# First full raw-Bass version of the fused cross-attention and mixture-of-experts block, with five hand-synchronised engine programs

A Trainium2 kernel in raw Bass, reviewed for correctness before it was run.

## The reference

~~~python
import numpy as np
import jax
import jax.numpy as jnp
def _softmax(x, axis=-1):
    return jax.nn.softmax(x, axis=axis)
def _gelu(x):
    return jax.nn.gelu(x, approximate=True)
def _silu(x):
    return jax.nn.silu(x)
def _sigmoid(x):
    return jax.nn.sigmoid(x)
def _layernorm(x, axis=-1, eps=1e-05):
    m = jnp.mean(x, axis=axis, keepdims=True)
    v = jnp.var(x, axis=axis, keepdims=True)
    return (x - m) / jnp.sqrt(v + eps)
def _scatter_add(tgt, idx, src, axis=0):
    return tgt.at[idx].add(src)
def _segment_sum(src, seg, n):
    return jax.ops.segment_sum(src, seg, n)
kernel_name = 'mk_xattn_ffn_d1_seqx_r8_facbec'
def setup_inputs(seed: int=0):
    np.random.seed(seed)
    _w = jnp.asarray
    def _rec_inputs():
        import jax
        import jax.numpy as jnp
        _rk = jax.random.key(seed)
        x = 0.0003765 + 1 * jax.random.normal(jax.random.fold_in(_rk, 1), (4, 256, 128), jnp.float32)
        _lenS = 256 - jax.random.randint(jax.random.fold_in(_rk, 7), (4,), 0, max(1, 256 // 4) + 1, jnp.int32)
        _lenS2 = 512 - jax.random.randint(jax.random.fold_in(_rk, 8), (4,), 0, max(1, 512 // 4) + 1, jnp.int32)
        _ctx_1024P = jax.random.normal(jax.random.fold_in(_rk, 11), (4, 16, 128), jnp.float32)
        _ctx_1024c = jax.random.dirichlet(jax.random.fold_in(_rk, 511), 0.3 * jnp.ones((16,), jnp.float32), (4, 512))
        _ctx_1024t = jnp.einsum('bsk,bkd->bsd', _ctx_1024c, _ctx_1024P)
        _ctx_1024t = _ctx_1024t * jax.lax.rsqrt(jnp.mean(jnp.square(_ctx_1024t)) + 1e-12) * 0.953939
        ctx_1024 = -0.000292821 + 1.00034 * (_ctx_1024t + 0.3 * jax.random.normal(jax.random.fold_in(_rk, 611), (4, 512, 128), jnp.float32))
        _validS = jnp.arange(256)[None, :] < _lenS[:, None]
        _validS2 = jnp.arange(512)[None, :] < _lenS2[:, None]
        _causal = jnp.tril(jnp.ones((256, 256), dtype=bool))
        mask_Bx1xSxS2_ik1 = jnp.where(jnp.broadcast_to(_validS2[:, None, None, :], (4, 1, 256, 512)), 1, 0).astype(jnp.int32)
        return (x, ctx_1024, mask_Bx1xSxS2_ik1)
    x, ctx_1024, mask_Bx1xSxS2_ik1 = _rec_inputs()
    def _L0_xattn_setup():
        import jax, jax.numpy as jnp
        import numpy as np
        HEADS = 16
        key = jax.random.key(seed)
        k1, k2, k3, k4, k5, k6 = jax.random.split(key, 6)
        N, L, E = (2, 256, 128)
        return {'values': jax.random.normal(k1, (N, L, E), dtype=jnp.float32), 'key': jax.random.normal(k2, (N, L, E), dtype=jnp.float32), 'query': jax.random.normal(k3, (N, L, E), dtype=jnp.float32), 'mask': jax.random.randint(k4, (N, 1, L, L), 0, 2, dtype=jnp.int32), 'W_out': jax.random.normal(k5, (E, E), dtype=jnp.float32) / np.sqrt(E), 'b_out': jax.random.normal(k6, (E,), dtype=jnp.float32) * 0.01}
    _L0_xattn_all = _L0_xattn_setup()
    _L0_xattn_in = {k: v for k, v in _L0_xattn_all.items() if k in ('W_out', 'b_out')}
    del _L0_xattn_all
    def _L0_ffn_setup():
        import jax, jax.numpy as jnp
        import numpy as np
        DIM = 128
        INTER = 256
        E = 8
        TOPK = 2
        ROUTE_SCALE = 1.0
        def _mlp(x, w1, w2, w3):
            h = jax.nn.silu(x @ w1.T) * (x @ w3.T)
            return h @ w2.T
        key = jax.random.key(seed)
        ks = jax.random.split(key, 10)
        s_in = 0.02
        return {'x': jax.random.normal(ks[0], (4, 256, DIM), dtype=jnp.float32), 'gate_w': jax.random.normal(ks[1], (E, DIM), dtype=jnp.float32) * s_in, 'gate_bias': jax.random.normal(ks[2], (E,), dtype=jnp.float32) * 0.01, 'w1': jax.random.normal(ks[3], (E, INTER, DIM), dtype=jnp.float32) * s_in, 'w2': jax.random.normal(ks[4], (E, DIM, INTER), dtype=jnp.float32) * s_in, 'w3': jax.random.normal(ks[5], (E, INTER, DIM), dtype=jnp.float32) * s_in, 'sw1': jax.random.normal(ks[6], (INTER, DIM), dtype=jnp.float32) * s_in, 'sw2': jax.random.normal(ks[7], (DIM, INTER), dtype=jnp.float32) * s_in, 'sw3': jax.random.normal(ks[8], (INTER, DIM), dtype=jnp.float32) * s_in}
    _L0_ffn_all = _L0_ffn_setup()
    _L0_ffn_in = {k: v for k, v in _L0_ffn_all.items() if k in ('gate_w', 'gate_bias', 'w1', 'w2', 'w3', 'sw1', 'sw2', 'sw3')}
    del _L0_ffn_all
    return {'x': x, 'ctx_1024': ctx_1024, 'mask_Bx1xSxS2_ik1': mask_Bx1xSxS2_ik1, 'L0_xattn_W_out': _L0_xattn_in['W_out'], 'L0_xattn_b_out': _L0_xattn_in['b_out'], 'L0_ffn_gate_w': _L0_ffn_in['gate_w'], 'L0_ffn_gate_bias': _L0_ffn_in['gate_bias'], 'L0_ffn_w1': _L0_ffn_in['w1'], 'L0_ffn_w2': _L0_ffn_in['w2'], 'L0_ffn_w3': _L0_ffn_in['w3'], 'L0_ffn_sw1': _L0_ffn_in['sw1'], 'L0_ffn_sw2': _L0_ffn_in['sw2'], 'L0_ffn_sw3': _L0_ffn_in['sw3']}
def reference(x, ctx_1024, mask_Bx1xSxS2_ik1, L0_xattn_W_out, L0_xattn_b_out, L0_ffn_gate_w, L0_ffn_gate_bias, L0_ffn_w1, L0_ffn_w2, L0_ffn_w3, L0_ffn_sw1, L0_ffn_sw2, L0_ffn_sw3):
    import jax
    import jax.numpy as jnp
    def _L0_xattn_ref(values, key, query, mask, W_out, b_out):
        import jax, jax.numpy as jnp
        import numpy as np
        HEADS = 16
        N, Lq, E = query.shape
        Lk = key.shape[1]
        H = HEADS
        D = E // H
        q = query.reshape(N, Lq, H, D)
        k = key.reshape(N, Lk, H, D)
        v = values.reshape(N, Lk, H, D)
        energy = jnp.einsum('nqhd,nkhd->nhqk', q, k)
        energy = jnp.where(mask == 0, jnp.float32(-1e+20), energy)
        attn = jax.nn.softmax(energy / np.float32(np.sqrt(D)), axis=3)
        out = jnp.einsum('nhqk,nkhd->nqhd', attn, v).reshape(N, Lq, H * D)
        return out @ W_out.T + b_out
    def _L0_ffn_ref(x, gate_w, gate_bias, w1, w2, w3, sw1, sw2, sw3):
        import jax, jax.numpy as jnp
        import numpy as np
        DIM = 128
        INTER = 256
        E = 8
        TOPK = 2
        ROUTE_SCALE = 1.0
        def _mlp(x, w1, w2, w3):
            h = jax.nn.silu(x @ w1.T) * (x @ w3.T)
            return h @ w2.T
        shape = x.shape
        xt = x.reshape(-1, DIM)
        T = xt.shape[0]
        logits = xt @ gate_w.T
        scores = jax.nn.softmax(logits.astype(jnp.float32), axis=-1)
        original_scores = scores
        biased = scores + gate_bias
        _, indices = jax.lax.top_k(biased, TOPK)
        weights = jnp.take_along_axis(original_scores, indices, axis=1)
        weights = (weights * ROUTE_SCALE).astype(x.dtype)
        combine = (jax.nn.one_hot(indices, E, dtype=weights.dtype) * weights[..., None]).sum(axis=1)
        y = jnp.zeros_like(xt)
        for e in range(E):
            y = y + _mlp(xt, w1[e], w2[e], w3[e]) * combine[:, e:e + 1]
        z = _mlp(xt, sw1, sw2, sw3)
        return (y + z).reshape(shape)
    x = x + _L0_xattn_ref(ctx_1024, ctx_1024, _layernorm(x, axis=-1), mask_Bx1xSxS2_ik1, L0_xattn_W_out, L0_xattn_b_out)
    x = x + _L0_ffn_ref(_layernorm(x, axis=-1), L0_ffn_gate_w, L0_ffn_gate_bias, L0_ffn_w1, L0_ffn_w2, L0_ffn_w3, L0_ffn_sw1, L0_ffn_sw2, L0_ffn_sw3)
    return x
_drawn_inputs = setup_inputs
def setup_inputs(seed=0):
    import zlib
    import numpy as np
    out = dict(_drawn_inputs(seed))
    spreads = {}
    factors = {'L0_xattn_b_out': 5.72,
     'L0_ffn_gate_w': 8.0,
     'L0_ffn_gate_bias': 8.0,
     'L0_ffn_w1': 8.0,
     'L0_ffn_w2': 8.0,
     'L0_ffn_w3': 8.0,
     'L0_ffn_sw1': 8.0,
     'L0_ffn_sw2': 8.0,
     'L0_ffn_sw3': 8.0}
    for name, (base, spread) in spreads.items():
        noise = np.random.default_rng([zlib.crc32(name.encode()), seed]).standard_normal(out[name].shape)
        drawn = base * np.exp(spread * noise) if base else spread * noise
        out[name] = jnp.asarray(drawn.astype(out[name].dtype))
    for name, factor in factors.items():
        out[name] = (out[name] * factor).astype(out[name].dtype)
    return out
~~~

## The kernel

A first version; none has passed the check yet.

The kernel computes layernorm, 16-head masked cross-attention, the residual, a second layernorm, top-2 routing and nine MLPs (one shared, eight routed) in one launch. It splits fp32 queries and keys into three bf16 parts stacked along the contraction axis, and folds the row-max shift and the mask into the score matmuls. Max scores run two steps ahead of the exponentials. Layernorm, output projection and gate matmuls are threaded through one shared PSUM bank in a fixed order. The FFN then runs as 18 pipelined units while the routing weights go through a transpose and a DRAM broadcast.

~~~python
from contextlib import ExitStack
import numpy as np
import concourse.bass as bass
from concourse import mybir
F32 = mybir.dt.float32
BF16 = mybir.dt.bfloat16
I32 = mybir.dt.int32
U32 = mybir.dt.uint32
ALU = mybir.AluOpType
ACT = mybir.ActivationFunctionType
AX = mybir.AxisListType
P = 128
B, SQ, D, SK = 4, 256, 128, 512
HEADS, DH = 16, 8
GH = 4
GROUPS = HEADS // GH
STEPS = B * GROUPS
KT = SK // P
QT = SQ // P
TOK = B * SQ
TT = TOK // P
E, INTER, TOPK = 8, 256, 2
MT = INTER // P
HALF = 512
NHALF = TOK // HALF
EPS = 1e-5
MASKED = -99957650920014020608.0
SCALE = 1.0 / float(np.sqrt(DH))
LOWEST = -3.0e38
K_PARTS = [0, 0, 0, 1, 1, 2]
Q_PARTS = [0, 1, 2, 0, 1, 0]
SLOTS = len(K_PARTS)
SHIFT_ROW = 64
SUM_ROW = DH
C_ID, C_SEL, C_MEAN, C_ONE, C_LT = 0, P, 2 * P, 3 * P, 4 * P
C_W = 4 * P + E * E
def build(nc, xT, ctxT, ctx, mask, wo, gateT, gbias, ffn, cst, outT, comb, k_scr, q_scr):
    with ExitStack() as st:
        def sb(name, shape, dt=F32):
            return st.enter_context(nc.sbuf_tensor(name, shape, dt))
        def sem(name):
            return st.enter_context(nc.semaphore(name))
        cs = sb("cs", [P, C_W])
        ident = cs[:, C_ID:C_ID + P]
        sel = cs[:, C_SEL:C_SEL + P]
        mean_w = cs[:, C_MEAN:C_MEAN + P]
        ones = cs[:, C_ONE:C_ONE + P]
        lower = cs[:, C_LT:C_LT + E * E]
        identb = sb("identb", [P, 2, P], BF16)
        xt = sb("xt", [P, TOK])
        kT = sb("kT", [P, B, SK])
        vN = sb("vN", [P, B * KT, D])
        mask_i = sb("mask_i", [P, B * QT, SK], I32)
        mask_b = sb("mask_b", [P, B * QT, SK], BF16)
        wo_sb = sb("wo_sb", [P, GROUPS, D])
        gate_sb = sb("gate_sb", [P, E])
        gb_sb = sb("gb_sb", [P, E])
        k_part = sb("k_part", [P, 3, SK], BF16)
        q_part = sb("q_part", [P, 3, SQ], BF16)
        k_rest = sb("k_rest", [P, SK])
        q_rest = sb("q_rest", [P, SQ])
        k_st = [sb(f"k_st{i}", [P, HEADS, SK], BF16) for i in range(2)]
        q_st = [sb(f"q_st{i}", [P, HEADS, SQ], BF16) for i in range(2)]
        v_st = sb("v_st", [P, GROUPS, KT, GH, 32])
        junk = sb("junk", [P, SK], BF16)
        rmax = sb("rmax", [P, 2, QT, GH])
        s_rest = sb("s_rest", [P, QT, GH])
        s_part = sb("s_part", [P, 2, QT, 3, GH], BF16)
        s_row = sb("s_row", [3 * GH, 2, SQ], BF16)
        prob = [sb(f"prob{i}", [P, KT, GH, SQ]) for i in range(2)]
        pv_sb = sb("pv_sb", [P, SQ])
        rsum = sb("rsum", [P, SQ])
        o_n = sb("o_n", [P, GROUPS, SQ])
        dif = [sb(f"dif{i}", [P, SQ]) for i in range(2)]
        sq = [sb(f"sq{i}", [P, SQ]) for i in range(2)]
        vareps = [sb(f"vareps{i}", [P, QT]) for i in range(2)]
        rstd = [sb(f"rstd{i}", [P, QT]) for i in range(2)]
        diag = [sb(f"diag{i}", [P, QT, P]) for i in range(2)]
        mhalf = sb("mhalf", [P, QT])
        qn = sb("qn", [P, SQ])
        x1 = sb("x1", [P, TOK])
        xn2 = sb("xn2", [P, TOK])
        lg = sb("lg", [P, TT, E])
        r1 = sb("r1", [P, TT])
        ex = sb("ex", [P, TT, E])
        scr = sb("scr", [P, TT, E])
        bia = sb("bia", [P, TT, E])
        gtm = sb("gtm", [P, TT, E, E])
        eqm = sb("eqm", [P, TT, E, E])
        rank = sb("rank", [P, TT, E])
        cw = sb("cw", [P, E, TT])
        cwT = sb("cwT", [E * TT, P])
        cb = sb("cb", [P, 2, TOK])
        w_sb = [sb(f"w_sb{i}", [P, 3 * INTER]) for i in range(2)]
        sil = [sb(f"sil{i}", [P, MT, HALF]) for i in range(2)]
        gat = [sb(f"gat{i}", [P, MT, HALF]) for i in range(2)]
        ot = sb("ot", [P, TOK])
        ps = st.enter_context(nc.psum_tensor("ps", [P, 8, 512], F32))
        MAXB, PVB, MISC = 4, 6, 7
        H3 = [2, 6]
        YB = 4
        cst_in, x0_in, x_in, k0_in, k_in, v_in, m0_in, m_in, wo_in, gate_in = [
            sem(n) for n in "cst_in x0_in x_in k0_in k_in v_in m0_in m_in wo_in gate_in".split()]
        k_stacked = [sem(f"k_stacked{i}") for i in range(2)]
        q_stacked = [sem(f"q_stacked{i}") for i in range(2)]
        shift_in = [sem(f"shift_in{i}") for i in range(2)]
        k_out = sem("k_out")
        q_out = sem("q_out")
        stacks_zero = sem("stacks_zero")
        identb_ok = sem("identb_ok")
        v_placed = sem("v_placed")
        v_zero = sem("v_zero")
        mask_ok = sem("mask_ok")
        kp_chain = sem("kp_chain")
        kp_ok = sem("kp_ok")
        qp_chain = sem("qp_chain")
        qp_ok = sem("qp_ok")
        max_scored = sem("max_scored")
        max_taken = sem("max_taken")
        sp_chain = sem("sp_chain")
        sp_ok = sem("sp_ok")
        srow_ok = sem("srow_ok")
        scored = sem("scored")
        exp_ok = sem("exp_ok")
        pv_ok = sem("pv_ok")
        pv_copied = sem("pv_copied")
        sum_ok = sem("sum_ok")
        rsum_ok = sem("rsum_ok")
        on_ok = sem("on_ok")
        misc_written = sem("misc_written")
        misc_read = sem("misc_read")
        x1_ok = sem("x1_ok")
        dif_ok = [sem(f"dif_ok{i}") for i in range(2)]
        sq_ok = [sem(f"sq_ok{i}") for i in range(2)]
        var_ok = [sem(f"var_ok{i}") for i in range(2)]
        rstd_ok = [sem(f"rstd_ok{i}") for i in range(2)]
        diag_ok = [sem(f"diag_ok{i}") for i in range(2)]
        norm_ok = [sem(f"norm_ok{i}") for i in range(2)]
        lg_ok = sem("lg_ok")
        r_chain = sem("r_chain")
        ex_in = sem("ex_in")
        ex_ok = sem("ex_ok")
        cw_ok = sem("cw_ok")
        cwT_ps = sem("cwT_ps")
        cwT_ok = sem("cwT_ok")
        comb_out = sem("comb_out")
        cb_in = [sem(f"cb_in{i}") for i in range(2)]
        w_in = [sem(f"w_in{i}") for i in range(2)]
        h1_ok = sem("h1_ok")
        h3_ok = sem("h3_ok")
        sil_ok = sem("sil_ok")
        scaled_ok = sem("scaled_ok")
        gat_ok = sem("gat_ok")
        y_ok = sem("y_ok")
        ot_ok = sem("ot_ok")
        out_done = sem("out_done")
        def misc_ops(n, u):
            b, g = divmod(n, GROUPS)
            ops = [("shift", n + 1)] if u == 1 and n + 1 < STEPS else []
            if g == 0 and b + 1 < B:
                ops += {0: [("mean1", b + 1)], 1: [("var1", b + 1)], 3: [("bc1", b + 1)]}.get(u, [])
            if g == 0 and u == 2 and b:
                ops += [("wout", b - 1)]
            if g == 1 and b:
                ops += {0: [("mean2", b - 1)], 1: [("var2", b - 1)], 3: [("bc2", b - 1)]}.get(u, [])
            if g == 2 and u == 1 and b:
                ops += [("gate", b - 1)]
            return ops
        misc_all = [("mean1", 0), ("var1", 0), ("bc1", 0), ("shift", 0)]
        for n in range(STEPS):
            for u in range(KT):
                misc_all += misc_ops(n, u)
        misc_all += [(w, B - 1) for w in ("wout", "mean2", "var2", "bc2", "gate")]
        misc_at = {op: i for i, op in enumerate(misc_all)}
        UNITS = (E + 1) * NHALF
        block = st.enter_context(nc.Block())
        @block.sync
        def _(sp):
            sp.dma_start(xt[:, 0:SQ], xT[:, 0:SQ]).then_inc(x0_in, 16)
            sp.dma_start(cs[:], cst).then_inc(cst_in, 16)
            sp.dma_start(mask_i[:, 0:QT, :], mask[0:SQ].rearrange("(t p) k -> p t k", p=P)).then_inc(m0_in, 16)
            sp.dma_start(xt[:, SQ:], xT[:, SQ:]).then_inc(x_in, 16)
            def stack(b):
                i = b % 2
                if b >= 2:
                    sp.wait_ge(scored, KT * GROUPS * (b - 1))
                else:
                    sp.wait_ge(stacks_zero, 2 * (b + 1))
                sp.wait_ge(kp_ok, b + 1)
                sp.dma_start(k_scr[b].rearrange("r p k -> p r k"), k_part[:]).then_inc(k_out, 16)
                sp.wait_ge(k_out, 16 * (b + 1))
                for s, part in enumerate(K_PARTS):
                    sp.dma_start(k_st[i][DH * s:DH * s + DH, :, :],
                                 k_scr[b, part].rearrange("(h d) k -> d h k", d=DH)).then_inc(k_stacked[i], 16)
                sp.wait_ge(qp_ok, b + 1)
                sp.dma_start(q_scr[b].rearrange("r p q -> p r q"), q_part[:]).then_inc(q_out, 16)
                sp.wait_ge(q_out, 16 * (b + 1))
                for s, part in enumerate(Q_PARTS):
                    sp.dma_start(q_st[i][DH * s:DH * s + DH, :, :],
                                 q_scr[b, part].rearrange("(h d) q -> d h q", d=DH)).then_inc(q_stacked[i], 16)
            def shift(n):
                b, g = divmod(n, GROUPS)
                sp.wait_ge(srow_ok, n + 1)
                for r in range(3):
                    row = SHIFT_ROW + r
                    sp.dma_start(q_st[b % 2][row:row + 1, GH * g:GH * g + GH, :],
                                 s_row[GH * r:GH * r + GH, n % 2, :]).then_inc(shift_in[n % 2], 16)
            stack(0)
            shift(0)
            for n in range(STEPS):
                b, g = divmod(n, GROUPS)
                if g == 1 and b + 1 < B:
                    stack(b + 1)
                if n + 1 < STEPS:
                    shift(n + 1)
            for e in range(2):
                sp.dma_start(w_sb[e][:], ffn[e]).then_inc(w_in[e], 16)
            sp.wait_ge(cwT_ok, 1)
            sp.dma_start(comb.rearrange("e (t p) -> (e t) p", p=P), cwT[:]).then_inc(comb_out, 16)
            sp.wait_ge(comb_out, 16)
            for e in range(E):
                if e >= 2:
                    sp.wait_ge(scaled_ok, NHALF * (e - 1))
                sp.dma_start(cb[:, e % 2, :], comb[e:e + 1, :].broadcast_to([P, TOK])).then_inc(cb_in[e % 2], 16)
                if e + 2 < E + 1:
                    sp.wait_ge(y_ok, NHALF * (e + 1))
                    sp.dma_start(w_sb[e % 2][:], ffn[e + 2]).then_inc(w_in[e % 2], 16)
            for h in range(NHALF):
                sp.wait_ge(ot_ok, h + 1)
                sp.dma_start(outT[:, h * HALF:(h + 1) * HALF], ot[:, h * HALF:(h + 1) * HALF]).then_inc(out_done, 16)
            sp.wait_ge(out_done, 16 * NHALF)
        @block.scalar
        def _(act):
            act.dma_start(kT[:, 0, :], ctxT[0]).then_inc(k0_in, 16)
            act.dma_start(vN[:], ctx.rearrange("(t p) d -> p t d", p=P)).then_inc(v_in, 16)
            act.dma_start(kT[:, 1:, :], ctxT[1:].rearrange("b d k -> d b k")).then_inc(k_in, 16)
            act.dma_start(mask_i[:, QT:, :], mask[SQ:].rearrange("(t p) k -> p t k", p=P)).then_inc(m_in, 16)
            act.dma_start(wo_sb[:], wo).then_inc(wo_in, 16)
            act.dma_start(gate_sb[:], gateT).then_inc(gate_in, 16)
            act.dma_start(gb_sb[:], gbias.broadcast_to([P, E])).then_inc(gate_in, 16)
            def square(i, b):
                act.wait_ge(dif_ok[i], b + 1)
                nc.scalar.activation(sq[i][:], dif[i][:], ACT.Square).then_inc(sq_ok[i], 1)
            def misc16():
                return ps[0:3 * GH, MISC, 0:SQ // 2].bitcast(BF16)
            def shift_copy(n):
                act.wait_ge(misc_written, misc_at["shift", n] + 1)
                if n >= 2:
                    act.wait_ge(shift_in[n % 2], 48 * (n // 2))
                nc.scalar.copy(s_row[:, n % 2, :], misc16()).then_inc(srow_ok, 1)
            def pv_copy(n):
                act.wait_ge(pv_ok, n + 1)
                if n:
                    act.wait_ge(on_ok, n)
                nc.scalar.copy(pv_sb[:], ps[:, PVB, 0:SQ]).then_inc(pv_copied, 1)
            square(0, 0)
            shift_copy(0)
            for n in range(STEPS):
                b, g = divmod(n, GROUPS)
                for u in range(KT):
                    if u == 0 and n:
                        pv_copy(n - 1)
                    act.wait_ge(scored, KT * n + u + 1)
                    if n >= 2 and u == 0:
                        act.wait_ge(pv_ok, n - 1)
                    bank = 2 * (u % 2)
                    nc.scalar.activation(prob[n % 2][:, u].rearrange("p j q -> p (j q)"),
                                         ps[:, bank:bank + 2, :].rearrange("p a q -> p (a q)"),
                                         ACT.Exp, scale=SCALE).then_inc(exp_ok, 1)
                    for what, i in misc_ops(n, u):
                        if what == "shift":
                            shift_copy(i)
                        if what == "mean1":
                            square(0, i)
                        if what == "mean2":
                            square(1, i)
            pv_copy(STEPS - 1)
            square(1, B - 1)
            act.wait_ge(ex_in, 1)
            nc.scalar.activation(ex[:], ex[:], ACT.Exp).then_inc(ex_ok, 1)
            def silu(v):
                act.wait_ge(h1_ok, v + 1)
                if v >= 2:
                    act.wait_ge(gat_ok, v - 1)
                nc.scalar.activation(sil[v % 2][:].rearrange("p m t -> p (m t)"),
                                     ps[:, 0:MT, :].rearrange("p m t -> p (m t)"), ACT.Silu).then_inc(sil_ok, 1)
            for v in range(UNITS):
                silu(v)
                if v == 0:
                    act.wait_ge(cwT_ps, 1)
                    nc.scalar.copy(cwT[:], ps[0:E * TT, YB + 1, 0:P]).then_inc(cwT_ok, 1)
        @block.gpsimd
        def _(pool):
            nc.gpsimd.memset(k_st[0][:].bitcast(U32), 0).then_inc(stacks_zero, 1)
            nc.gpsimd.memset(v_st[:], 0.0).then_inc(v_zero, 1)
            nc.gpsimd.memset(mhalf[:], -0.5).then_inc(v_zero, 1)
            pool.wait_ge(v_zero, 1)
            nc.gpsimd.memset(v_st[:, :, :, :, SUM_ROW:SUM_ROW + 1], 1.0).then_inc(v_zero, 1)
            def power(i, b):
                pool.wait_ge(var_ok[i], b + 1)
                nc.gpsimd.tensor_tensor(rstd[i][:], vareps[i][:], mhalf[:], ALU.pow).then_inc(rstd_ok[i], 1)
            def split_q(b):
                pool.wait_ge(norm_ok[0], b + 1)
                pool.wait_ge(q_out, 16 * b)
                nc.gpsimd.tensor_copy(q_part[:, 0, :], qn[:]).then_inc(qp_chain, 1)
                pool.wait_ge(qp_chain, 3 * b + 1)
                nc.gpsimd.tensor_tensor(q_rest[:], qn[:], q_part[:, 0, :], ALU.subtract).then_inc(qp_chain, 1)
                pool.wait_ge(qp_chain, 3 * b + 2)
                nc.gpsimd.tensor_copy(q_part[:, 1, :], q_rest[:]).then_inc(qp_chain, 1)
                pool.wait_ge(qp_chain, 3 * b + 3)
                nc.gpsimd.tensor_tensor(q_part[:, 2, :], q_rest[:], q_part[:, 1, :], ALU.subtract).then_inc(qp_ok, 1)
            def split_k(b):
                if b == 1:
                    pool.wait_ge(k_in, 16)
                pool.wait_ge(k_out, 16 * b)
                nc.gpsimd.tensor_copy(k_part[:, 0, :], kT[:, b, :]).then_inc(kp_chain, 1)
                pool.wait_ge(kp_chain, 3 * b + 1)
                nc.gpsimd.tensor_tensor(k_rest[:], kT[:, b, :], k_part[:, 0, :], ALU.subtract).then_inc(kp_chain, 1)
                pool.wait_ge(kp_chain, 3 * b + 2)
                nc.gpsimd.tensor_copy(k_part[:, 1, :], k_rest[:]).then_inc(kp_chain, 1)
                pool.wait_ge(kp_chain, 3 * b + 3)
                nc.gpsimd.tensor_tensor(k_part[:, 2, :], k_rest[:], k_part[:, 1, :], ALU.subtract).then_inc(kp_ok, 1)
            def place_v(n):
                b, g = divmod(n, GROUPS)
                if n >= GROUPS:
                    pool.wait_ge(pv_ok, n - GROUPS + 1)
                nc.gpsimd.tensor_copy(
                    v_st[:, g, :, :, 0:DH],
                    vN[:, KT * b:KT * b + KT, GH * DH * g:GH * DH * (g + 1)].rearrange("p t (j d) -> p t j d", d=DH)
                ).then_inc(v_placed, 1)
            power(0, 0)
            nc.gpsimd.memset(k_st[1][:].bitcast(U32), 0).then_inc(stacks_zero, 1)
            pool.wait_ge(stacks_zero, 4)
            nc.gpsimd.memset(k_st[1][SHIFT_ROW:SHIFT_ROW + 3, :, :], 1.0).then_inc(stacks_zero, 1)
            pool.wait_ge(v_in, 16)
            pool.wait_ge(v_zero, 3)
            for n in range(GROUPS):
                place_v(n)
            split_k(1)
            for n in range(STEPS):
                b, g = divmod(n, GROUPS)
                for u in range(KT):
                    for what, i in misc_ops(n, u):
                        if what == "var1":
                            power(0, i)
                        if what == "bc1":
                            split_q(i)
                        if what == "var2":
                            power(1, i)
                    if u == 2 and n and n + GROUPS - 1 < STEPS:
                        place_v(n + GROUPS - 1)
                    if g == 3 and u == 2 and b + 2 < B:
                        split_k(b + 2)
            power(1, B - 1)
            for v in range(NHALF, UNITS):
                e, h = v // NHALF - 1, v % NHALF
                pool.wait_ge(cb_in[e % 2], 16 * (e // 2 + 1))
                pool.wait_ge(sil_ok, v + 1)
                s = sil[v % 2]
                nc.gpsimd.tensor_tensor(s[:], s[:], cb[:, e % 2:e % 2 + 1, h * HALF:(h + 1) * HALF].broadcast_to([P, MT, HALF]),
                                        ALU.mult).then_inc(scaled_ok, 1)
        @block.vector
        def _(dve):
            V = nc.vector
            V.memset(q_st[0][:].bitcast(U32), 0).then_inc(stacks_zero, 1)
            dve.wait_ge(stacks_zero, 2)
            V.memset(k_st[0][SHIFT_ROW:SHIFT_ROW + 3, :, :], 1.0).then_inc(stacks_zero, 1)
            def norm_dif(i, b):
                src = (xt, x1)[i]
                dve.wait_ge(misc_written, misc_at[f"mean{i + 1}", b] + 1)
                if i == 1:
                    dve.wait_ge(x1_ok, b + 1)
                V.tensor_tensor(dif[i][:], src[:, SQ * b:SQ * (b + 1)], ps[:, MISC, 0:SQ],
                                ALU.subtract).then_inc(dif_ok[i], 1)
            def norm_var(i, b):
                dve.wait_ge(misc_written, misc_at[f"var{i + 1}", b] + 1)
                V.tensor_scalar(vareps[i][:], ps[:, MISC, 0:QT], EPS, None, ALU.add).then_inc(var_ok[i], 1)
            def norm_diag(i, b):
                dve.wait_ge(rstd_ok[i], b + 1)
                for t in range(QT):
                    ins = V.tensor_scalar(diag[i][:, t, :], ident, rstd[i][:, t:t + 1], None, ALU.mult)
                ins.then_inc(diag_ok[i], 1)
            def norm_out(i, b):
                dve.wait_ge(misc_written, misc_at[f"bc{i + 1}", b] + 1)
                if i == 0 and b:
                    dve.wait_ge(qp_ok, b)
                out = (qn[:], xn2[:, SQ * b:SQ * (b + 1)])[i]
                V.tensor_tensor(out, dif[i][:], ps[:, MISC, 0:SQ], ALU.mult).then_inc(norm_ok[i], 1)
            def masks(b):
                dve.wait_ge(m_in if b else m0_in, 16)
                V.tensor_scalar(mask_b[:, QT * b:QT * (b + 1), :], mask_i[:, QT * b:QT * (b + 1), :], 0.0, MASKED,
                                ALU.is_equal, ALU.mult).then_inc(mask_ok, 1)
            def row_max(n, j):
                b = n // GROUPS
                for t in range(QT):
                    dve.wait_ge(max_scored, QT * (GH * n + j) + t + 1)
                    V.tensor_tensor_reduce(out=junk[:], in0=ps[:, MAXB + t, :], in1=mask_b[:, QT * b + t, :],
                                           scale=1.0, scalar=LOWEST, op0=ALU.add, op1=ALU.max,
                                           accum_out=rmax[:, n % 2, t, j:j + 1]).then_inc(max_taken, 1)
            def shift_parts(n):
                i = n % 2
                dve.wait_ge(max_taken, QT * GH * (n + 1))
                if n >= 2:
                    dve.wait_ge(srow_ok, n - 1)
                V.tensor_scalar(s_part[:, i, :, 0, :], rmax[:, i], -1.0, None, ALU.mult).then_inc(sp_chain, 1)
                dve.wait_ge(sp_chain, 3 * n + 1)
                V.scalar_tensor_tensor(out=s_rest[:], in0=rmax[:, i], scalar=-1.0, in1=s_part[:, i, :, 0, :],
                                       op0=ALU.mult, op1=ALU.subtract).then_inc(sp_chain, 1)
                dve.wait_ge(sp_chain, 3 * n + 2)
                V.tensor_copy(s_part[:, i, :, 1, :], s_rest[:]).then_inc(sp_chain, 1)
                dve.wait_ge(sp_chain, 3 * n + 3)
                V.tensor_tensor(s_part[:, i, :, 2, :], s_rest[:], s_part[:, i, :, 1, :],
                                ALU.subtract).then_inc(sp_ok, 1)
            def normalize(n):
                dve.wait_ge(sum_ok, n + 1)
                V.reciprocal(rsum[:], ps[:, PVB, SQ:2 * SQ]).then_inc(rsum_ok, 1)
                dve.wait_ge(rsum_ok, n + 1)
                V.tensor_tensor(o_n[:, n % GROUPS, :], pv_sb[:], rsum[:], ALU.mult).then_inc(on_ok, 1)
            def residual(b):
                dve.wait_ge(misc_written, misc_at["wout", b] + 1)
                V.tensor_tensor(x1[:, SQ * b:SQ * (b + 1)], ps[:, MISC, 0:SQ], xt[:, SQ * b:SQ * (b + 1)],
                                ALU.add).then_inc(x1_ok, 1)
            def gate_copy(b):
                dve.wait_ge(misc_written, misc_at["gate", b] + 1)
                V.tensor_copy(lg[:, QT * b:QT * (b + 1), :],
                              ps[:, MISC, 0:QT * E].rearrange("p (t e) -> p t e", e=E)).then_inc(lg_ok, 1)
            def misc_use(what, i):
                if what in ("mean1", "mean2"):
                    norm_dif(int(what[-1]) - 1, i)
                if what in ("var1", "var2"):
                    norm_var(int(what[-1]) - 1, i)
                if what in ("bc1", "bc2"):
                    norm_out(int(what[-1]) - 1, i)
                if what == "wout":
                    residual(i)
                if what == "gate":
                    gate_copy(i)
            def split(part, rest, src, chain, done):
                V.tensor_copy(part[:, 0, :], src).then_inc(chain, 1)
                dve.wait_ge(chain, 1)
                V.tensor_tensor(rest[:], src, part[:, 0, :], ALU.subtract).then_inc(chain, 1)
                dve.wait_ge(chain, 2)
                V.tensor_copy(part[:, 1, :], rest[:]).then_inc(chain, 1)
                dve.wait_ge(chain, 3)
                V.tensor_tensor(part[:, 2, :], rest[:], part[:, 1, :], ALU.subtract).then_inc(done, 1)
            dve.wait_ge(x0_in, 16)
            norm_dif(0, 0)
            V.tensor_copy(identb[:, 0, :], ident).then_inc(identb_ok, 1)
            V.tensor_copy(identb[:, 1, :], ident).then_inc(identb_ok, 1)
            norm_var(0, 0)
            dve.wait_ge(k0_in, 16)
            split(k_part, k_rest, kT[:, 0, :], kp_chain, kp_ok)
            norm_diag(0, 0)
            norm_out(0, 0)
            dve.wait_ge(norm_ok[0], 1)
            split(q_part, q_rest, qn[:], qp_chain, qp_ok)
            masks(0)
            V.memset(q_st[1][:].bitcast(U32), 0).then_inc(stacks_zero, 1)
            dve.wait_ge(mask_ok, 1)
            for n in range(2):
                for j in range(GH):
                    row_max(n, j)
                shift_parts(n)
            for n in range(STEPS):
                b, g = divmod(n, GROUPS)
                for u in range(KT):
                    if n + 2 < STEPS:
                        if u == 0 and (n + 2) % GROUPS == 0:
                            dve.wait_ge(mask_ok, (n + 2) // GROUPS + 1)
                        row_max(n + 2, u)
                    for what, i in misc_ops(n, u):
                        misc_use(what, i)
                    if u == 1 and n:
                        normalize(n - 1)
                    if u == 2:
                        if g == 0 and b + 1 < B:
                            norm_diag(0, b + 1)
                            masks(b + 1)
                        if g == 1 and b:
                            norm_diag(1, b - 1)
                    if u == 3 and n + 2 < STEPS:
                        shift_parts(n + 2)
            normalize(STEPS - 1)
            residual(B - 1)
            norm_dif(1, B - 1)
            norm_var(1, B - 1)
            norm_diag(1, B - 1)
            norm_out(1, B - 1)
            gate_copy(B - 1)
            def gate_unit(v):
                dve.wait_ge(h3_ok, v + 1)
                if v >= NHALF:
                    dve.wait_ge(scaled_ok, v - NHALF + 1)
                else:
                    dve.wait_ge(sil_ok, v + 1)
                if v >= 2:
                    dve.wait_ge(y_ok, v - 1)
                bank = H3[v % 2]
                V.tensor_tensor(gat[v % 2][:], sil[v % 2][:], ps[:, bank:bank + MT, :], ALU.mult).then_inc(gat_ok, 1)
            steps = [0]
            def link(ins):
                steps[0] += 1
                ins.then_inc(r_chain, 1)
                dve.wait_ge(r_chain, steps[0])
            dve.wait_ge(lg_ok, B)
            dve.wait_ge(gate_in, 32)
            link(V.tensor_reduce(r1[:], lg[:], AX.X, ALU.max))
            V.tensor_tensor(ex[:], lg[:], r1[:].unsqueeze(2).broadcast_to([P, TT, E]), ALU.subtract).then_inc(ex_in, 1)
            dve.wait_ge(ex_ok, 1)
            link(V.tensor_reduce(r1[:], ex[:], AX.X, ALU.add))
            link(V.reciprocal(r1[:], r1[:]))
            link(V.tensor_tensor(scr[:], ex[:], r1[:].unsqueeze(2).broadcast_to([P, TT, E]), ALU.mult))
            link(V.tensor_tensor(bia[:], scr[:], gb_sb[:].unsqueeze(1).broadcast_to([P, TT, E]), ALU.add))
            other = bia[:].unsqueeze(2).broadcast_to([P, TT, E, E])
            own = bia[:].unsqueeze(3).broadcast_to([P, TT, E, E])
            V.tensor_tensor(gtm[:], other, own, ALU.is_gt).then_inc(r_chain, 1)
            steps[0] += 1
            link(V.tensor_tensor(eqm[:], other, own, ALU.is_equal))
            link(V.tensor_tensor(eqm[:], eqm[:], lower.rearrange("p (a b) -> p a b", a=E).unsqueeze(1)
                                 .broadcast_to([P, TT, E, E]), ALU.mult))
            link(V.tensor_tensor(gtm[:], gtm[:], eqm[:], ALU.add))
            link(V.tensor_reduce(rank[:], gtm[:], AX.X, ALU.add))
            V.scalar_tensor_tensor(out=cw[:].rearrange("p e t -> p t e"), in0=rank[:], scalar=float(TOPK), in1=scr[:],
                                   op0=ALU.is_lt, op1=ALU.mult).then_inc(cw_ok, 1)
            for v in range(UNITS):
                gate_unit(v)
            for h in range(NHALF):
                dve.wait_ge(y_ok, UNITS - NHALF + h + 1)
                V.tensor_tensor(ot[:, h * HALF:(h + 1) * HALF], ps[:, YB + h, :], x1[:, h * HALF:(h + 1) * HALF],
                                ALU.add).then_inc(ot_ok, 1)
        @block.tensor
        def _(pe):
            T = nc.tensor
            def misc_start(what, i):
                k = misc_at[what, i]
                reads = {"mean1": lambda j: (dif_ok[0], j + 1), "mean2": lambda j: (dif_ok[1], j + 1),
                         "var1": lambda j: (var_ok[0], j + 1), "var2": lambda j: (var_ok[1], j + 1),
                         "bc1": lambda j: (norm_ok[0], j + 1), "bc2": lambda j: (norm_ok[1], j + 1),
                         "shift": lambda j: (srow_ok, j + 1), "wout": lambda j: (x1_ok, j + 1),
                         "gate": lambda j: (lg_ok, j + 1)}
                if k:
                    w, j = misc_all[k - 1]
                    pe.wait_ge(*reads[w](j))
            def misc_op(what, i):
                misc_start(what, i)
                out = ps[:, MISC, :]
                if what in ("mean1", "mean2"):
                    src = xt if what == "mean1" else x1
                    if what == "mean1":
                        pe.wait_ge(*((x_in, 16) if i else (x0_in, 16)))
                    else:
                        pe.wait_ge(x1_ok, i + 1)
                    ins = T.matmul(out[:, 0:SQ], mean_w, src[:, SQ * i:SQ * (i + 1)], start=True, stop=True)
                if what in ("var1", "var2"):
                    z = int(what[-1]) - 1
                    pe.wait_ge(sq_ok[z], i + 1)
                    for t in range(QT):
                        ins = T.matmul(out[:, t:t + 1], sq[z][:, P * t:P * (t + 1)], mean_w[:, 0:1], start=True, stop=True)
                if what in ("bc1", "bc2"):
                    z = int(what[-1]) - 1
                    pe.wait_ge(diag_ok[z], i + 1)
                    ins = T.matmul(out[:, 0:SQ], ones, diag[z][:].rearrange("p t q -> p (t q)"), start=True, stop=True)
                if what == "shift":
                    pe.wait_ge(sp_ok, i + 1)
                    for t in range(QT):
                        ins = T.transpose(out[0:3 * GH, P // 2 * t:P // 2 * (t + 1)].bitcast(BF16),
                                          s_part[:, i % 2, t].rearrange("p r j -> p (r j)"), identb[:, 0, :])
                if what == "wout":
                    if i == 0:
                        pe.wait_ge(wo_in, 16)
                    pe.wait_ge(on_ok, GROUPS * (i + 1))
                    for g in range(GROUPS):
                        ins = T.matmul(out[:, 0:SQ], wo_sb[:, g, :], o_n[:, g, :], start=(g == 0), stop=(g == GROUPS - 1))
                if what == "gate":
                    if i == 0:
                        pe.wait_ge(gate_in, 32)
                    pe.wait_ge(norm_ok[1], i + 1)
                    for t in range(QT):
                        ins = T.matmul(out[:, E * t:E * (t + 1)], xn2[:, SQ * i + P * t:SQ * i + P * (t + 1)], gate_sb[:],
                                       start=True, stop=True)
                ins.then_inc(misc_written, 1)
            def max_scores(n, j):
                b, g = divmod(n, GROUPS)
                if g == 0 and j == 0:
                    pe.wait_ge(k_stacked[b % 2], 16 * SLOTS * (b // 2 + 1))
                    pe.wait_ge(q_stacked[b % 2], 16 * SLOTS * (b // 2 + 1))
                h = GH * g + j
                for t in range(QT):
                    r = QT * (GH * n + j) + t
                    if r >= QT:
                        pe.wait_ge(max_taken, r - QT + 1)
                    T.matmul(ps[:, MAXB + t, :], q_st[b % 2][:, h, P * t:P * (t + 1)], k_st[b % 2][:, h, :],
                             start=True, stop=True).then_inc(max_scored, 1)
            def scores(n, u):
                b, g = divmod(n, GROUPS)
                if u == 0:
                    pe.wait_ge(shift_in[n % 2], 48 * (n // 2 + 1))
                if KT * n + u >= 2:
                    pe.wait_ge(exp_ok, KT * n + u - 1)
                for a in range(2):
                    out = ps[:, 2 * (u % 2) + a, :]
                    for c in range(2):
                        h = GH * g + 2 * a + c
                        T.matmul(out[:, SQ * c:SQ * (c + 1)], k_st[b % 2][:, h, P * u:P * (u + 1)], q_st[b % 2][:, h, :],
                                 start=(c == 0), stop=False, skip_group_check=True)
                    for t in range(QT):
                        ins = T.matmul(out.rearrange("p (c q) -> p c q", c=2)[:, :, P * t:P * (t + 1)],
                                       mask_b[:, QT * b + t, P * u:P * (u + 1)], identb[:],
                                       start=False, stop=(t == QT - 1), skip_group_check=True)
                ins.then_inc(scored, 1)
            def values(n):
                pe.wait_ge(exp_ok, KT * (n + 1))
                pe.wait_ge(v_placed, n + 1)
                if n:
                    pe.wait_ge(rsum_ok, n)
                for u in range(KT):
                    for j in range(GH):
                        ins = T.matmul(ps[32 * j:32 * j + 32, PVB, 0:SQ], v_st[:, n % GROUPS, u, j, :],
                                       prob[n % 2][:, u, j, :], start=(u == 0), stop=(u == KT - 1),
                                       skip_group_check=True)
                ins.then_inc(pv_ok, 1)
            def sums(n):
                pe.wait_ge(pv_copied, n + 1)
                T.matmul(ps[:, PVB, SQ:2 * SQ], sel, pv_sb[:], start=True, stop=True).then_inc(sum_ok, 1)
            pe.wait_ge(cst_in, 16)
            misc_op("mean1", 0)
            misc_op("var1", 0)
            misc_op("bc1", 0)
            pe.wait_ge(identb_ok, 2)
            for j in range(GH):
                max_scores(0, j)
            for j in range(GH):
                if j == 2:
                    misc_op("shift", 0)
                max_scores(1, j)
            pe.wait_ge(mask_ok, 1)
            for n in range(STEPS):
                for u in range(KT):
                    if u == 0 and n:
                        values(n - 1)
                    scores(n, u)
                    if n + 2 < STEPS:
                        max_scores(n + 2, u)
                    if u == 1 and n:
                        sums(n - 1)
                    for what, i in misc_ops(n, u):
                        misc_op(what, i)
            def weights(v):
                return w_sb[v // NHALF % 2]
            def h1(v):
                e, h = divmod(v, NHALF)
                if h == 0:
                    pe.wait_ge(w_in[e % 2], 16 * (e // 2 + 1))
                pe.wait_ge(*((sil_ok, v) if v else (exp_ok, KT * STEPS)))
                for m in range(MT):
                    ins = T.matmul(ps[:, m, :], weights(v)[:, P * m:P * (m + 1)], xn2[:, HALF * h:HALF * (h + 1)],
                                   start=True, stop=True)
                ins.then_inc(h1_ok, 1)
            def h3(v):
                h = v % NHALF
                if v >= 2:
                    pe.wait_ge(gat_ok, v - 1)
                for m in range(MT):
                    ins = T.matmul(ps[:, H3[v % 2] + m, :], weights(v)[:, INTER + P * m:INTER + P * (m + 1)],
                                   xn2[:, HALF * h:HALF * (h + 1)], start=True, stop=True)
                ins.then_inc(h3_ok, 1)
            def down(v):
                e, h = divmod(v, NHALF)
                pe.wait_ge(gat_ok, v + 1)
                if v == 1:
                    pe.wait_ge(cwT_ok, 1)
                for m in range(MT):
                    ins = T.matmul(ps[:, YB + h, :], weights(v)[:, 2 * INTER + P * m:2 * INTER + P * (m + 1)],
                                   gat[v % 2][:, m, :], start=(e == 0 and m == 0), stop=(e == E and m == MT - 1),
                                   skip_group_check=True)
                ins.then_inc(y_ok, 1)
            values(STEPS - 1)
            h1(0)
            sums(STEPS - 1)
            misc_op("wout", B - 1)
            h3(0)
            for what in ("mean2", "var2", "bc2", "gate"):
                misc_op(what, B - 1)
            pe.wait_ge(lg_ok, B)
            for v in range(1, UNITS + 1):
                if v < UNITS:
                    h1(v)
                    h3(v)
                if v == 2:
                    pe.wait_ge(cw_ok, 1)
                    T.transpose(ps[0:E * TT, YB + 1, 0:P], cw[:].rearrange("p e t -> p (e t)"), ident).then_inc(cwT_ps, 1)
                down(v - 1)
def kernel(**inputs):
    import concourse.bacc as _bacc
    from concourse.bass_utils import run_bass_kernel_spmd as _run
    a = {k: np.asarray(v) for k, v in inputs.items()}
    w_out, b_out = a["L0_xattn_W_out"], a["L0_xattn_b_out"]
    wo = np.zeros((GH, 32, GROUPS, D), np.float32)
    wo[:, 0:DH] = w_out.T.reshape(GROUPS, GH, DH, D).transpose(1, 2, 0, 3)
    wo[0, SUM_ROW, 0] = b_out
    def up(w, sw):
        return np.concatenate([sw[None], w]).transpose(0, 2, 1)
    def down(w, sw):
        return np.concatenate([sw[None], w]).transpose(0, 2, 1).reshape(E + 1, MT, P, D).transpose(0, 2, 1, 3).reshape(E + 1, P, MT * D)
    ffn = np.concatenate([up(a["L0_ffn_w1"], a["L0_ffn_sw1"]), up(a["L0_ffn_w3"], a["L0_ffn_sw3"]),
                          down(a["L0_ffn_w2"], a["L0_ffn_sw2"])], axis=2)
    cst = np.zeros((P, C_W), np.float32)
    cst[:, C_ID:C_ID + P] = np.eye(P)
    cst[32 * (np.arange(P) // 32) + SUM_ROW, C_SEL + np.arange(P)] = 1.0
    cst[:, C_MEAN:C_MEAN + P] = 1.0 / D
    cst[:, C_ONE:C_ONE + P] = 1.0
    cst[:, C_LT:] = np.tril(np.ones((E, E)), -1).reshape(-1)
    arrays = {
        "xT": a["x"].reshape(TOK, D).T, "ctxT": a["ctx_1024"].transpose(0, 2, 1), "ctx": a["ctx_1024"].reshape(B * SK, D),
        "mask": a["mask_Bx1xSxS2_ik1"].reshape(TOK, SK), "wo": wo.reshape(P, GROUPS, D), "gateT": a["L0_ffn_gate_w"].T,
        "gbias": a["L0_ffn_gate_bias"].reshape(1, E), "ffn": ffn, "cst": cst,
    }
    arrays = {f"in_{k}": np.ascontiguousarray(v) for k, v in arrays.items()}
    nc = _bacc.Bacc("TRN2", target_bir_lowering=False, num_devices=1)
    args = [nc.dram_tensor(k, v.shape, mybir.dt.from_np(v.dtype), kind="ExternalInput").ap() for k, v in arrays.items()]
    out = nc.dram_tensor("out_0_dram", (P, TOK), F32, kind="ExternalOutput").ap()
    comb = nc.dram_tensor("comb_dram", (E, TOK), F32, kind="Internal").ap()
    k_scr = nc.dram_tensor("k_scr", (B, 3, P, SK), BF16, kind="Internal").ap()
    q_scr = nc.dram_tensor("q_scr", (B, 3, P, SQ), BF16, kind="Internal").ap()
    build(nc, *args, out, comb, k_scr, q_scr)
    r = _run(nc, [arrays], core_ids=[0])
    got = np.asarray(r.results[0]["out_0_dram"])
    return np.ascontiguousarray(got.T).reshape(B, SQ, D)
~~~

## The check

The check is the build for the chip, then a run in the instruction-level simulator with its race detector on. The run must end, and the outputs must be finite and agree with the reference within bounds. The ways it can end:

A. it passes
B. a data race: two accesses to the same memory (SBUF, PSUM or DRAM) that nothing orders, a PSUM bank conflict among them
C. a semaphore race: a wait that different increments can meet, or an increment or clear that is not ordered with a wait and can change what the wait sees
D. deadlock or hang: instructions wait on each other for ever, whether the build finds the cycle, the simulator stops, or the run times out
E. NaN or inf turns up in an output or on the way
F. wrong values: finite, but they differ from the reference by more than the check allows
G. a read of memory that was never written or still holds another tile's data, or an access out of bounds
H. the build refuses the kernel: no space, an operand or instruction that the hardware rules do not allow, or a check of the builder such as low-precision accumulation
I. the chip stops the program with an error

## The review, before the run

**Least trusted place: the FFN start, PE against ACT.**

ACT runs `silu(0)`, and then, under `if v == 0:`, executes `act.wait_ge(cwT_ps, 1)` and copies `cwT`. Only after that does it reach `silu(1)`. So `sil_ok` can be at most 1 until `cwT_ps` is raised.

PE raises `cwT_ps` inside its loop under `if v == 2:`, which stands after `h1(v)` and `h3(v)`. `h1` has `pe.wait_ge(*((sil_ok, v) if v else (exp_ok, KT * STEPS)))` before its matmuls. Tracing PE:
- `h1(0)` waits `exp_ok` 64 and passes.
- At v=1, `h1(1)` waits `sil_ok` 1 and passes, `h3(1)` runs, and `down(0)` waits `gat_ok` 1 and passes.
- At v=2, `h1(2)` waits `sil_ok` 2. That needs `silu(1)`, which sits behind the `cwT_ps` wait on ACT. The transpose that raises `cwT_ps` is still behind `h1(2)` on PE.

Both queues are in order and no other instruction increments either semaphore. DVE then stops in `gate_unit(1)` at `sil_ok` 2, SP at `cwT_ok`, and Pool at `cb_in`. The cycle does not depend on timing.

**Could something be reported earlier?**

`stacks_zero` takes increments from Pool and DVE. The first three are determined: both buffer-0 memsets, then the buffer-0 ones rows. Pool's `wait_ge(stacks_zero, 4)` is meant for its own `k_st[1]` memset. DVE's `q_st[1]` memset is unordered with that memset and could supply the fourth count. SP's `2 * (b + 1)` = 4 for `stack(1)` is loose in the same way.

For SP's stack DMAs the data is still ordered. `kp_ok` 2 follows the `k_st[1]` memsets in Pool order, and `norm_ok[0]` 2 follows the `q_st[1]` memset in DVE order. A strict semaphore check could still object.

`power(0, 0)` reads `mhalf` on Pool without waiting `v_zero` 2. Each partition stays on one Q7 core, which the Trainium skill's GPSIMD Engine Reference says works through instructions in order. A strict same-engine check might still complain.

**Space.** The SBUF tensors sum to 212,552 bytes per partition, about 212,672 with 32-byte rounding. The Trainium skill's SBUF page gives about 208 KiB usable, which is 212,992. It fits, barely. PSUM uses all eight banks.

**Checked and found safe**
- Score banks 0–3: `exp_ok, KT * n + u - 1` protects the two-deep reuse.
- Max banks 4 and 5: `max_taken, r - QT + 1` protects each bank.
- Bank 6: `values` waits `rsum_ok`, `sums` waits `pv_copied`, and `pv_copy` waits `on_ok`.
- Bank 7: `misc_start` waits for the previous operation's reader, and `misc_all` matches the issue order.
- `prob`: ACT waits `pv_ok, n - 1` before overwriting a slot.
- `v_st`: `place_v` waits `pv_ok, n - GROUPS + 1`.
- `k_part` and `q_part`: reuse waits on `k_out` and `q_out`, and the chain counts advance by three per batch.
- `s_row`: `shift_copy` waits 48 × (n // 2), matching three DMAs of 16.
- `k_st` and `q_st`: batches 2 and 3 wait `scored` 16 and 32, the right counts for the earlier batch in each slot.
- Attention-loop order: each misc result is requested after its producer on every engine, so no cycle turned up in the 16 steps.
- Accumulation flags: `start=(c == 0)` clears the bank's bits once, the other half overwrites, and the mask matmuls then add. In `values` the four groups occupy separate quadrants, which the Trainium skill's PSUM page treats as independent.
- Uninitialised reads: stack rows outside the data slots are zeroed, and the ones and shift rows are at 64–66.

**Numerics.** For b ≥ 2, `max_scores` reads shift rows left from batch b − 2, so the computed max is offset by the old one. Softmax is invariant to a row shift, and the remaining exponent is SCALE times an ordinary row max. No overflow follows. Masked entries become zero.

**Builder doubts.** The shift DMA pairs a `[1, 4, 256]` destination with a `[4, 256]` source. Pool `pow` and the `tensor_tensor_reduce` form are also unproven here.

Chances: A 1%, B 9%, C 12%, D 62%, E 2%, F 2%, G 2%, H 9%, I 1%.

Forecast: D.

## The result

The version failed with a data race.

~~~text
RaceCondition: Single-core race (core 0)
READ(mhalf) without proper synchronization with prior op WRITE(mhalf) which is Pool instruction #7, but this READ is only synchronized with Pool instructions through #6.
Prior Instruction I-554 :  PL Memset out=[dt.float32@mhalf_set:[[2, 128], [1, 2]]] mode=Const constant=3204448256  update:S[v_zero]++1
Current Instruction I-558 :  PL TensorTensor wait:S[var_ok0]>=1 out=[dt.float32@rstd0_set:[[2, 128], [1, 2]]] in=[dt.float32@vareps0_set:[[2, 128], [1, 2]], dt.float32@mhalf_set:[[2, 128], [1, 2]]] op=AluOpType.pow  update:S[rstd_ok0]++1
~~~

## The repair

A later version passed the same check. Against the failing version:

~~~diff
--- before.py
+++ after.py
@@ -62,7 +62,7 @@
         k_st = [sb(f"k_st{i}", [P, HEADS, SK], BF16) for i in range(2)]
         q_st = [sb(f"q_st{i}", [P, HEADS, SQ], BF16) for i in range(2)]
         v_st = sb("v_st", [P, GROUPS, KT, GH, 32])
-        junk = sb("junk", [P, SK], BF16)
+        junk = sb("junk", [P, QT, SK], BF16)
         rmax = sb("rmax", [P, 2, QT, GH])
         s_rest = sb("s_rest", [P, QT, GH])
         s_part = sb("s_part", [P, 2, QT, 3, GH], BF16)
@@ -94,7 +94,6 @@
         w_sb = [sb(f"w_sb{i}", [P, 3 * INTER]) for i in range(2)]
         sil = [sb(f"sil{i}", [P, MT, HALF]) for i in range(2)]
         gat = [sb(f"gat{i}", [P, MT, HALF]) for i in range(2)]
-        ot = sb("ot", [P, TOK])
         ps = st.enter_context(nc.psum_tensor("ps", [P, 8, 512], F32))
         MAXB, PVB, MISC = 4, 6, 7
         H3 = [2, 6]
@@ -106,7 +105,8 @@
         shift_in = [sem(f"shift_in{i}") for i in range(2)]
         k_out = sem("k_out")
         q_out = sem("q_out")
-        stacks_zero = sem("stacks_zero")
+        stack_zero = [sem(f"stack_zero{i}") for i in range(2)]
+        ones_ok = [sem(f"ones_ok{i}") for i in range(2)]
         identb_ok = sem("identb_ok")
         v_placed = sem("v_placed")
         v_zero = sem("v_zero")
@@ -185,7 +185,7 @@
                 if b >= 2:
                     sp.wait_ge(scored, KT * GROUPS * (b - 1))
                 else:
-                    sp.wait_ge(stacks_zero, 2 * (b + 1))
+                    sp.wait_ge(stack_zero[i], 2)
                 sp.wait_ge(kp_ok, b + 1)
                 sp.dma_start(k_scr[b].rearrange("r p k -> p r k"), k_part[:]).then_inc(k_out, 16)
                 sp.wait_ge(k_out, 16 * (b + 1))
@@ -227,7 +227,7 @@
                     sp.dma_start(w_sb[e % 2][:], ffn[e + 2]).then_inc(w_in[e % 2], 16)
             for h in range(NHALF):
                 sp.wait_ge(ot_ok, h + 1)
-                sp.dma_start(outT[:, h * HALF:(h + 1) * HALF], ot[:, h * HALF:(h + 1) * HALF]).then_inc(out_done, 16)
+                sp.dma_start(outT[:, h * HALF:(h + 1) * HALF], x1[:, h * HALF:(h + 1) * HALF]).then_inc(out_done, 16)
             sp.wait_ge(out_done, 16 * NHALF)
         @block.scalar
         def _(act):
@@ -286,12 +286,12 @@
                                      ps[:, 0:MT, :].rearrange("p m t -> p (m t)"), ACT.Silu).then_inc(sil_ok, 1)
             for v in range(UNITS):
                 silu(v)
-                if v == 0:
+                if v == 1:
                     act.wait_ge(cwT_ps, 1)
                     nc.scalar.copy(cwT[:], ps[0:E * TT, YB + 1, 0:P]).then_inc(cwT_ok, 1)
         @block.gpsimd
         def _(pool):
-            nc.gpsimd.memset(k_st[0][:].bitcast(U32), 0).then_inc(stacks_zero, 1)
+            nc.gpsimd.memset(k_st[0][:].bitcast(U32), 0).then_inc(stack_zero[0], 1)
             nc.gpsimd.memset(v_st[:], 0.0).then_inc(v_zero, 1)
             nc.gpsimd.memset(mhalf[:], -0.5).then_inc(v_zero, 1)
             pool.wait_ge(v_zero, 1)
@@ -328,12 +328,13 @@
                     v_st[:, g, :, :, 0:DH],
                     vN[:, KT * b:KT * b + KT, GH * DH * g:GH * DH * (g + 1)].rearrange("p t (j d) -> p t j d", d=DH)
                 ).then_inc(v_placed, 1)
+            pool.wait_ge(v_zero, 3)
             power(0, 0)
-            nc.gpsimd.memset(k_st[1][:].bitcast(U32), 0).then_inc(stacks_zero, 1)
-            pool.wait_ge(stacks_zero, 4)
-            nc.gpsimd.memset(k_st[1][SHIFT_ROW:SHIFT_ROW + 3, :, :], 1.0).then_inc(stacks_zero, 1)
+            nc.gpsimd.memset(k_st[1][:].bitcast(U32), 0).then_inc(stack_zero[1], 1)
+            pool.wait_ge(stack_zero[1], 2)
+            nc.gpsimd.memset(k_st[1][SHIFT_ROW:SHIFT_ROW + 3, :, :], 1.0).then_inc(ones_ok[1], 1)
+            pool.wait_ge(ones_ok[1], 1)
             pool.wait_ge(v_in, 16)
-            pool.wait_ge(v_zero, 3)
             for n in range(GROUPS):
                 place_v(n)
             split_k(1)
@@ -362,9 +363,10 @@
         @block.vector
         def _(dve):
             V = nc.vector
-            V.memset(q_st[0][:].bitcast(U32), 0).then_inc(stacks_zero, 1)
-            dve.wait_ge(stacks_zero, 2)
-            V.memset(k_st[0][SHIFT_ROW:SHIFT_ROW + 3, :, :], 1.0).then_inc(stacks_zero, 1)
+            V.memset(q_st[0][:].bitcast(U32), 0).then_inc(stack_zero[0], 1)
+            V.memset(q_st[1][:].bitcast(U32), 0).then_inc(stack_zero[1], 1)
+            dve.wait_ge(stack_zero[0], 2)
+            V.memset(k_st[0][SHIFT_ROW:SHIFT_ROW + 3, :, :], 1.0).then_inc(ones_ok[0], 1)
             def norm_dif(i, b):
                 src = (xt, x1)[i]
                 dve.wait_ge(misc_written, misc_at[f"mean{i + 1}", b] + 1)
@@ -394,7 +396,7 @@
                 b = n // GROUPS
                 for t in range(QT):
                     dve.wait_ge(max_scored, QT * (GH * n + j) + t + 1)
-                    V.tensor_tensor_reduce(out=junk[:], in0=ps[:, MAXB + t, :], in1=mask_b[:, QT * b + t, :],
+                    V.tensor_tensor_reduce(out=junk[:, t, :], in0=ps[:, MAXB + t, :], in1=mask_b[:, QT * b + t, :],
                                            scale=1.0, scalar=LOWEST, op0=ALU.add, op1=ALU.max,
                                            accum_out=rmax[:, n % 2, t, j:j + 1]).then_inc(max_taken, 1)
             def shift_parts(n):
@@ -455,7 +457,6 @@
             dve.wait_ge(norm_ok[0], 1)
             split(q_part, q_rest, qn[:], qp_chain, qp_ok)
             masks(0)
-            V.memset(q_st[1][:].bitcast(U32), 0).then_inc(stacks_zero, 1)
             dve.wait_ge(mask_ok, 1)
             for n in range(2):
                 for j in range(GH):
@@ -526,7 +527,7 @@
                 gate_unit(v)
             for h in range(NHALF):
                 dve.wait_ge(y_ok, UNITS - NHALF + h + 1)
-                V.tensor_tensor(ot[:, h * HALF:(h + 1) * HALF], ps[:, YB + h, :], x1[:, h * HALF:(h + 1) * HALF],
+                V.tensor_tensor(x1[:, h * HALF:(h + 1) * HALF], ps[:, YB + h, :], x1[:, h * HALF:(h + 1) * HALF],
                                 ALU.add).then_inc(ot_ok, 1)
         @block.tensor
         def _(pe):
@@ -582,6 +583,7 @@
             def max_scores(n, j):
                 b, g = divmod(n, GROUPS)
                 if g == 0 and j == 0:
+                    pe.wait_ge(ones_ok[b % 2], 1)
                     pe.wait_ge(k_stacked[b % 2], 16 * SLOTS * (b // 2 + 1))
                     pe.wait_ge(q_stacked[b % 2], 16 * SLOTS * (b // 2 + 1))
                 h = GH * g + j
~~~

## Which parts matter

Each of these was run through the same check:

- only the part of the repair at lines 230 to 289 (from `sp.dma_start(outT[:, h * HALF:(h + 1) * HALF], ot[:, h * HALF:(h + 1) `) of the failing version: failed with a data race, as before
- the repair without its part at lines 65 to 97 (from `junk = sb("junk", [P, SK], BF16)`) of the failing version: was refused by the build ("IndexError: too many indices for AP: access pattern is 2-dimensional, but 3 were indexed /   line 728, in kernel: build(nc, *args, out, comb, k_scr, q_scr) /   line 364, in build: @block.vector")

## Why

The message names `mhalf` as written by Pool and read by Pool. In code order, Pool clears `k_st[0]`, clears `v_st` (first increment of `v_zero`), then runs `nc.gpsimd.memset(mhalf[:], -0.5).then_inc(v_zero, 1)` (second increment). It then waits `pool.wait_ge(v_zero, 1)` and writes the ones column of `v_st` (third increment). `power(0, 0)` follows, and its `tensor_tensor` reads `mhalf` behind one further wait, `pool.wait_ge(var_ok[i], b + 1)`. The wait that would cover the write, `pool.wait_ge(v_zero, 3)`, comes later, after `power(0, 0)` and the two `k_st[1]` memsets.

The arithmetic fits the text. A count of 1 on `v_zero` proves only the `v_st` memset, and the `mhalf` memset is the next Pool instruction. The checker says the same: the write is Pool #7, and the read is synchronised only through #6. `var_ok[0]` is raised by DVE after x, PE and ACT work, and nothing in that chain waits on the `mhalf` memset. The checker does not take Pool's program order as ordering. Later `power` calls come after the wait for 3, so only `power(0, 0)` is exposed.

The repair moves `pool.wait_ge(v_zero, 3)` above `power(0, 0)`. Only three instructions raise `v_zero`, so 3 requires all of them, `mhalf` included. That is real ordering, not a silenced check.

No run isolates that line. The run with only the part at lines 230 to 289 still ended in a data race. So the change from `if v == 0:` to `if v == 1:` is not the cure for this fault. The run without lines 65 to 97 was refused with an IndexError, because `junk[:, t, :]` needs the three-dimensional declaration. It says nothing about any race.

The other edits concern matters that the printed message does not name:

- **ACT and PE, by reading.** On ACT, `silu(1)` stands after the wait on `cwT_ps`. On PE, the transpose that raises `cwT_ps` stands after `h1(2)`, which waits `sil_ok` 2. ACT therefore waits for PE's transpose and PE waits for ACT's `silu(1)`. The new condition lets `silu(1)` go first. That the old order hangs was not run.
- **`junk`.** Within one step's eight row-max instructions, the waits on `max_scored` and `max_taken` order each only after the one two before it. Two slots make writes to one slot two instructions apart; the single slot left neighbouring writes unordered. Not run on its own.
- **`stacks_zero`.** The old count of 4 could be met by `k_st[0]`, `q_st[0]`, the first ones rows and `q_st[1]`, without `k_st[1]`. One semaphore per buffer and `ones_ok` remove that ambiguity. Whether the checker would have objected was not run.
- **`ot`.** Writing the result into `x1` frees 4,096 bytes per partition, while `junk` grows by 1,024. The old tensors sum to 212,552 bytes, so the larger `junk` would pass 208 KiB (212,992) if `ot` stayed.

A smaller repair for the printed message is the moved wait alone, not run. By the reading above, the unordered `junk` writes and the hang would remain behind it.

## On a chip

Harm on a chip is doubtful: the Trainium skill's GPSIMD Engine Reference warns of stale reads across partitions that a different Q7 core wrote, while here each partition of `mhalf` is written and read by the same core, and the `var_ok[0]` wait probably adds delay, which is not ordering. That page does not say that a core's earlier write has landed before its next instruction reads, so safety is not proved either, and no chip run is shown.

## The review in hindsight

The review named the cause but chose another letter. It wrote that "`power(0, 0)` reads `mhalf` on Pool without waiting `v_zero` 2", then gave it little weight because "Each partition stays on one Q7 core", adding only that a strict same-engine check might still complain. That is an argument about the chip. The check is a race detector, and whether it accepts engine program order was left open. B got 9%.

The kernel's own Pool code pointed the other way. It places `pool.wait_ge(v_zero, 1)` between two Pool writes to `v_st`, and `pool.wait_ge(qp_chain, 3 * b + 1)` between a Pool write and the Pool read of it, both lane for lane within a partition. The same habit is missing before `power(0, 0)`, and the full wait stands a few lines too late.

The question was also what fails first. `power(0, 0)` runs during the first layernorm, long before `silu(1)`, so an unordered read there comes ahead of a hang in the FFN. The hang was traced correctly in code order and the repair changes that very line, but no run shows it. The remark that the stack data is "still ordered" is a different claim: that a later instruction's increment also covers earlier instructions of its engine. The message's "through #6" fits that claim.

## What to carry to other kernels

In hand-synchronised code, check every same-engine write and later read for a wait that covers that write, directly or through other engines, or an explicit drain; the detector here did not accept Pool's program order in place of one. When several setup writes share one semaphore, count which of them a wait for 1 proves, and see whether the full-count wait stands before the first reader. When two faults are found, place both in execution order before naming the first failure.
